# A change to a kernel

A Trainium2 kernel in Tile for eight cores. Each change is traced through the code before it is run; then its result is given, and at the end why.

## The inputs

From the reference program:

~~~python
kernel_name = 'mk_seq_preln_d1_jaxref_r4_dba53b'
~~~

The reference program's inputs, by name, type and shape, before any split over the cores:

~~~text
L0_attn_hidden_states: bfloat16 [8, 1024, 256]
L0_attn_cos: bfloat16 [256, 16]
L0_attn_sin: bfloat16 [256, 16]
L0_attn_wq: bfloat16 [256, 256]
L0_attn_bq: bfloat16 [256]
L0_attn_wk: bfloat16 [256, 256]
L0_attn_wv: bfloat16 [256, 256]
L0_attn_bv: bfloat16 [256]
L0_attn_wo: bfloat16 [256, 256]
L0_attn_bo: bfloat16 [256]
L0_ffn_gate_w: bfloat16 [16, 256]
L0_ffn_Wg: bfloat16 [16, 512, 256]
L0_ffn_Wu: bfloat16 [16, 512, 256]
L0_ffn_Wd: bfloat16 [16, 256, 512]
L0_ffn_Ws_g: bfloat16 [512, 256]
L0_ffn_Ws_u: bfloat16 [512, 256]
L0_ffn_Ws_d: bfloat16 [256, 512]
~~~

## The kernel

This version passes the check below. Lines that stand in the diff are not repeated here, as marked.

~~~python
from concourse import mybir
import concourse.bass as bass
from concourse.kernels.custom_comms.mesh import tile_mesh_allgather_device
BF = mybir.dt.bfloat16
F32 = mybir.dt.float32
I32 = mybir.dt.int32
AF = mybir.ActivationFunctionType
OP = mybir.AluOpType
AX = mybir.AxisListType
PSUM = bass.MemoryType.PSUM
ALL = [list(range(8))]
EPS = 1e-5
# ... lines 13 to 18 stand in the diff
def kernel(tc, ins, outs):
    nc = tc.nc
    x_in = ins["L0_attn_hidden_states"]
    wtp_ = tc.tile_pool(name="wtp", bufs=1)
    wtp = wtp_.__enter__()
    const = tc.tile_pool(name="const", bufs=1)
    cp = const.__enter__()
    atc_ = tc.tile_pool(name="atc", bufs=1)
    ac = atc_.__enter__()
# ... lines 28 to 80 stand in the diff
    x1 = cp.tile([128, NT, 256], F32, name="x1")
    h2 = cp.tile([128, NT, 256], BF, name="h2")
# ... lines 83 to 88 stand in the diff
            for k in range(2):
                nc.sync.dma_start(dst[:, k, e0:e0 + n, :].rearrange("p e f -> p (e f)"), src[:, k * 128:(k + 1) * 128], transpose=True)
        for k in range(4):
            nc.sync.dma_start(wTd[:, k, e0:e0 + n, :].rearrange("p e f -> p (e f)"), wd[:, k * 128:(k + 1) * 128], transpose=True)
    def layernorm(pool, src, t0, n, tag):
        st_ = pool.tile([128, n, 6], F32, name=f"st_{tag}", tag=f"st{n}")
        mv = pool.tile([128, n, 2], F32, name=f"mv_{tag}", tag=f"mv{n}")
        for i in range(n):
            nc.vector.bn_stats(st_[:, i, :], src[:, t0 + i, :])
            nc.vector.bn_aggr(mv[:, i, :], st_[:, i, :])
        rs = pool.tile([128, n], F32, name=f"rs_{tag}", tag=f"rs{n}")
        nc.scalar.activation(rs[:], mv[:, :, 1], AF.Ln, bias=epsb[:])
        nc.scalar.activation(rs[:], rs[:], AF.Exp, scale=-0.5)
        return mv, rs
    tri = cp.tile([128, 128], BF, name="tri")
    onesb = cp.tile([128, 128], BF, name="onesb")
    iot = cp.tile([128, 128], BF, name="iot")
    grp = cp.tile([128, 8, 16], BF, name="grp")
    jp1 = cp.tile([128, 1], F32, name="jp1")
    def routing_consts():
        nc.gpsimd.memset(tri[:], 1.0)
        nc.gpsimd.affine_select(out=tri[:], in_=tri[:], compare_op=OP.is_ge, fill=0.0, base=0,
                                pattern=[[1, 128]], channel_multiplier=-1)
        nc.gpsimd.memset(onesb[:], 1.0)
        iot_i = ac.tile([128, 128], I32, name="iot_i")
        nc.gpsimd.iota(iot_i[:], pattern=[[1, 128]], base=1, channel_multiplier=0)
        nc.gpsimd.tensor_copy(iot[:], iot_i[:])
        grp1 = ac.tile([128, 16], F32, name="grp1")
        nc.vector.tensor_reduce(grp1[:], idf[:].rearrange("p (j e) -> p e j", e=16), AX.X, OP.add)
        nc.gpsimd.tensor_copy(grp[:], grp1[:].unsqueeze(1).broadcast_to([128, 8, 16]))
        jw_i = ac.tile([128, 8, 16], I32, name="jw_i")
        nc.gpsimd.iota(jw_i[:], pattern=[[1, 8], [0, 16]], base=1, channel_multiplier=0)
        jw = ac.tile([128, 128], F32, name="jw")
        nc.gpsimd.tensor_copy(jw[:], jw_i[:].rearrange("p j e -> p (j e)"))
        nc.gpsimd.tensor_tensor(jw[:], jw[:], idf[:], op=OP.mult)
        nc.vector.tensor_reduce(jp1[:], jw[:], AX.X, OP.add)
    with tc.tile_pool(name="att", bufs=1) as ap_, tc.tile_pool(name="pp", bufs=4) as ppool, \
            tc.tile_pool(name="wk", bufs=2) as wk, tc.tile_pool(name="wk1", bufs=1) as wk1, \
            tc.tile_pool(name="sc", bufs=2, space=PSUM) as scp, \
            tc.tile_pool(name="avp", bufs=1, space=PSUM) as avp, \
            tc.tile_pool(name="misc", bufs=1, space=PSUM) as mp:
        def misc(dt=F32):
            return mp.tile([128, 512 if dt == F32 else 1024], dt, name="m_f" if dt == F32 else "m_b", tag="m")
        xn = ap_.tile([128, NT, 256], BF, name="xn")
        xT = ap_.tile([128, 2, 1024], BF, name="xT")
        qT = [ap_.tile([128, 1024], BF, name=f"qT{g}") for g in range(4)]
# ... lines 135 to 149 stand in the diff
                nc.vector.tensor_copy(xT[:, 1, hf * 512:(hf + 1) * 512], tp[:, 512:1024])
            else:
                nc.vector.tensor_copy(xT[:, :, hf * 512:(hf + 1) * 512], tp[:].rearrange("p (k n) -> p k n", k=2))
        def proj_mm(ps, nm, g, hf):
# ... lines 154 to 274 stand in the diff
                while n and queue:
                    (g, kt, h), p, i = queue.pop(0)
                    n -= 1
                    if kt == 0 and h == 0:
                        cur[g] = avp.tile([128, 512], F32, name="av", tag="av")
                    o = cur[g]
# ... lines 281 to 291 stand in the diff
                v = tr[:, 0:512].rearrange("p (q h d) -> p q h d", q=4, h=4)
                rc = wk.tile([128, 4, 4, 1], F32, name="rc", tag="rc")
                nc.vector.reciprocal(rc[:], v[:, :, :, 16:17])
                nc.vector.tensor_tensor(att[:, qh * 4:qh * 4 + 4, g * 64:(g + 1) * 64].rearrange("p q (h d) -> p q h d", d=16),
                                        v[:, :, :, 0:16], rc[:].broadcast_to([128, 4, 4, 16]), op=OP.mult)
            n3 = (len(tiles) + 2) // 3
            for T in range(n3):
                part = tiles[3 * T:3 * T + 3]
                s = scp.tile([128, 3, 512], F32, name="s", tag="s")
                for i, (g, kt, h) in enumerate(part):
                    nc.tensor.matmul(s[:, i, :], lhsT=kT[g][h * 32:h * 32 + 32, kt * 128:(kt + 1) * 128],
                                     rhs=qT[g][h * 32:h * 32 + 32, qh * 512:(qh + 1) * 512], start=True, stop=True)
                p = ppool.tile([128, 3, 512], BF, name="p", tag="p")
# ... lines 305 to 327 stand in the diff
            tc.tile_pool(name="psB", bufs=1, space=PSUM) as pb:
        whl = mo.tile([128, NT, 16, 2], BF, name="whl")
        nc.gpsimd.tensor_copy(whl[:, :, :, 0], st[:])
        nc.gpsimd.tensor_tensor(whl[:, :, :, 1], st[:], whl[:, :, :, 0], op=OP.subtract)
        srp_ = tc.tile_pool(name="srp", bufs=1)
        srp = srp_.__enter__()
        st8 = srp.tile([128, NT, 8, 16], F32, name="st8")
        nc.vector.tensor_copy(st8[:], st[:].unsqueeze(2).broadcast_to([128, NT, 8, 16]))
        se = srp.tile([128, 1024], F32, name="se")
        for hf in range(2):
            sep = pa.tile([128, 512], F32, name="sep", tag="x")
            for i in range(4):
                nc.tensor.transpose(sep[:, i * 128:(i + 1) * 128], st8[:, hf * 4 + i].rearrange("p j e -> p (j e)"), idf[:])
            nc.scalar.copy(se[:, hf * 512:(hf + 1) * 512], sep[:])
        rm = mo.tile([128, 1], F32, name="rm")
        nc.vector.tensor_reduce(rm[:], se[:], AX.X, OP.max)
        stepw = mo.tile([128, SEARCH], F32, name="stepw")
        for i in range(SEARCH):
            nc.vector.tensor_scalar(stepw[:, i:i + 1], rm[:], 1.001 * 9.0 ** -(i + 1), None, op0=OP.mult)
        lo = mo.tile([128, 1], F32, name="lo0")
        nc.vector.memset(lo[:], 0.0)
        junk = srp.tile([128, 1024], BF, name="junk")
        x2 = x1
        def ffn_gu(e, rhs_of_k, n):
            hT = mw.tile([128, 4, 128], BF, name="hT", tag="hT")
            gp = pa.tile([128, 4, 128], F32, name="gp", tag="gp")
            up = pa.tile([128, 4, 128], F32, name="up", tag="up")
            for ft in range(4):
                for dst, j in ((gp, 0), (up, 1)):
                    for k in range(2):
                        nc.tensor.matmul(dst[:, ft, :], lhsT=(wTg, wTu)[j][:, k, e, ft * 128:ft * 128 + 128],
                                         rhs=rhs_of_k(k), start=(k == 0), stop=(k == 1))
            gg = mw.tile([128, 4, 128], BF, name="gg", tag="gg")
            nc.scalar.activation(gg[:], gp[:], AF.Gelu)
            nc.vector.tensor_tensor(hT[:], gg[:], up[:], op=OP.mult)
            return hT
        def ffn_down(e, hT, ps):
# ... lines 365 to 371 stand in the diff
        for i in range(SEARCH):
            thr = mw.tile([128, 1], F32, name="thr", tag="thr")
            nc.vector.scalar_tensor_tensor(thr[:], jp1[:], stepw[:, i:i + 1], lo[:], op0=OP.mult, op1=OP.add)
            cnt = mw.tile([128, 1], F32, name="cnt", tag="cnt")
            nc.vector.tensor_scalar(junk[:], se[:], thr[:], None, op0=OP.is_ge, op1=OP.add, accum_out=cnt[:])
            ind = mw.tile([128, 1], BF, name="ind", tag="ind")
            nc.vector.tensor_scalar(ind[:], cnt[:], CAP - 0.5, None, op0=OP.is_ge)
            nn = pb.tile([128, 1], F32, name="nn", tag="sp")
            nc.tensor.matmul(nn[:], lhsT=grp[:].rearrange("p j e -> p (j e)"), rhs=ind[:], start=True, stop=True)
            lo2 = mw.tile([128, 1], F32, name="lo2", tag="lo2")
            nc.vector.scalar_tensor_tensor(lo2[:], nn[:], stepw[:, i:i + 1], lo[:], op0=OP.mult, op1=OP.add)
            lo = lo2
            if i < 8:
                shared(i)
        tb = mo.tile([16, 128], F32, name="tb")
        nc.vector.tensor_copy(tb[:], lo[0:16, :].broadcast_to([16, 128]))
        tps = pb.tile([128, 16], F32, name="tps", tag="sp")
        nc.tensor.transpose(tps[:], tb[:], idf[0:16, 0:16])
        mask = mo.tile([128, NT, 16], BF, name="mask")
        nc.vector.tensor_tensor(mask[:], st[:], tps[:].unsqueeze(1).broadcast_to([128, NT, 16]), op=OP.is_ge)
        csm = pa.tile([128, NT, 16], F32, name="csm", tag="x")
        nc.tensor.matmul(csm[:].rearrange("p t e -> p (t e)"), lhsT=tri[:], rhs=mask[:].rearrange("p t e -> p (t e)"),
                         start=True, stop=False, skip_group_check=True)
        for t in range(NT - 1):
            nc.tensor.matmul(csm[:, t + 1:, :], lhsT=onesb[:], rhs=mask[:, t:t + 1, :].broadcast_to([128, NT - 1 - t, 16]),
                             start=False, stop=(t == NT - 2), skip_group_check=True)
        slot = mo.tile([128, NT, 16], F32, name="slot")
        nc.vector.tensor_tensor(slot[:], csm[:], mask[:], op=OP.mult)
        srp_.__exit__(None, None, None)
        exq_ = tc.tile_pool(name="exq", bufs=1)
        exq = exq_.__enter__()
        selT = exq.tile([128, NE, 1024], BF, name="selT")
        eo = exq.tile([128, NE, 256], BF, name="eo")
        for e in range(NE):
            sel = mw.tile([128, NT, 128], BF, name="sel", tag="sel")
            for t in range(NT):
                eng = nc.gpsimd if t in (3, 7) else nc.vector
                eng.tensor_scalar(sel[:, t, :], iot[:], slot[:, t, e:e + 1], None, op0=OP.is_equal)
            xp = pa.tile([128, 512], F32, name="xp", tag="x")
            for k in range(2):
                for t in range(NT):
                    nc.tensor.matmul(xp[:, k * 128:(k + 1) * 128], lhsT=h2[:, t, k * 128:(k + 1) * 128], rhs=sel[:, t, :],
                                     start=(t == 0), stop=(t == NT - 1))
            for t in range(NT):
                nc.tensor.matmul(xp[:, 256:258], lhsT=sel[:, t, :], rhs=whl[:, t, e, :], start=(t == 0), stop=(t == NT - 1))
            xk = mw.tile([128, 2, 128], BF, name="xk", tag="xk")
            nc.scalar.copy(xk[:].rearrange("p k n -> p (k n)"), xp[:, 0:256])
            wc = mw.tile([128, 1], F32, name="wc", tag="wc")
            nc.vector.tensor_reduce(wc[:], xp[:, 256:258], AX.X, OP.add)
            sp = pb.tile([128, 1024], BF, name="sp", tag="sp")
            for t in range(NT):
                nc.tensor.transpose(sp[:, t * 128:(t + 1) * 128], sel[:, t, :], idb[:])
            nc.vector.tensor_copy(selT[:, e, :], sp[:])
            hT = ffn_gu(e + 1, lambda k: xk[:, k, :], 128)
            ps = pb.tile([128, 256], F32, name="dp", tag="dp")
            ffn_down(e + 1, hT, ps[:])
            nc.scalar.activation(eo[:, e, :], ps[:], AF.Copy, scale=wc[:])
        y = mo.tile([128, NT, 256], BF, name="y")
        for t in range(NT):
            ps = pa.tile([128, 256], F32, name="yp", tag="x")
            for e in range(NE):
                nc.tensor.matmul(ps[:], lhsT=selT[:, e, t * 128:(t + 1) * 128], rhs=eo[:, e, :], start=(e == 0), stop=(e == NE - 1))
            nc.vector.tensor_tensor(y[:, t, :], ps[:], x2[:, t, :], op=OP.add)
        every = wtp.tile([128, 8, 2048], BF, name="every", offset=0)
        tile_mesh_allgather_device(tc, every[:], y[:].rearrange("p t d -> p (t d)"), "R p f -> S p R f", replica_groups=ALL)
        for r in range(8):
            nc.sync.dma_start(outs[0][r].rearrange("(t p) d -> p t d", p=128), every[:, r, :].rearrange("p (t d) -> p t d", t=NT))
        exq_.__exit__(None, None, None)
    const.__exit__(None, None, None)
    wtp_.__exit__(None, None, None)
~~~

## The check

Each version is built for the chip and then run in the instruction-level simulator with its race detector on. The run must end, and the outputs must be finite and agree with the reference within bounds. A version can fail by a data race, a semaphore race, a deadlock, NaN or inf, wrong values, a read of memory that it has not written, or a refusal by the build. The simulator fills memory that was never written with NaN and refuses most reads of bytes that still belong to an earlier tile. Tile gives a tile its slot at its first write; tiles of one tag take their slots in the order in which the code first writes them, while other ready work may be reordered; a deadlock over slots is found when the kernel is built.

## Change 1, to the kernel above

~~~diff
--- before.py
+++ after.py
@@ -13,6 +13,7 @@
 NT = 8
 NE = 16
 CAP = 128
+SAFE = 60.0
 SEARCH = 9
 def input_shard_spec():
     return {"L0_attn_hidden_states": (("core_a", "core_b", "hbm"), None, None)}
@@ -28,53 +29,66 @@
     nc.scalar.preload_act_table_set("natural_log_exp_and_others")
     x_sb = ac.tile([128, NT, 256], BF, name="x_sb")
     xr = x_in[0].rearrange("(t p) d -> p t d", p=128)
-    for i in range(4):
-        nc.sync.dma_start(x_sb[:, 2 * i:2 * i + 2, :], xr[:, 2 * i:2 * i + 2, :])
-    wraw = {}
-    for nm in ("wk", "wq", "wv", "wo"):
-        t = ac.tile([128, 2, 256], BF, name=f"{nm}_sb")
-        nc.scalar.dma_start(t[:], ins["L0_attn_" + nm][:, :].rearrange("(k p) n -> p k n", p=128))
-        wraw[nm] = t
-    brow = ac.tile([1, 2, 256], BF, name="brow")
-    nc.scalar.dma_start(brow[:, 0, :], ins["L0_attn_bq"][:].unsqueeze(0))
+    wraw = {nm: ac.tile([128, 2, 256], BF, name=f"{nm}_sb") for nm in ("wk", "wq", "wv", "wo")}
+    def load_w(eng, nm):
+        eng.dma_start(wraw[nm][:], ins["L0_attn_" + nm][:, :].rearrange("(k p) n -> p k n", p=128))
+    brow = ac.tile([1, 256], BF, name="brow")
     cs_sb = ac.tile([128, 2, 2, 16], BF, name="cs_sb")
+    bv_bc = ac.tile([128, 256], BF, name="bv_bc")
+    bo_row = ac.tile([1, 256], BF, name="bo_row")
+    gw_sb = ac.tile([16, 256], BF, name="gw_sb")
+    nc.sync.dma_start(x_sb[:, 0:2, :], xr[:, 0:2, :])
+    nc.scalar.dma_start(x_sb[:, 2:4, :], xr[:, 2:4, :])
+    load_w(nc.sync, "wk")
+    load_w(nc.scalar, "wq")
+    nc.gpsimd.dma_start(brow[:], ins["L0_attn_bq"][:].unsqueeze(0))
+    nc.sync.dma_start(x_sb[:, 4:8, :], xr[:, 4:8, :])
+    load_w(nc.sync, "wv")
+    nc.sync.dma_start(bv_bc[:], ins["L0_attn_bv"][:].partition_broadcast(128))
     nc.sync.dma_start(cs_sb[:, 0], ins["L0_attn_cos"][:, :].rearrange("(t p) d -> p t d", p=128))
     nc.sync.dma_start(cs_sb[:, 1], ins["L0_attn_sin"][:, :].rearrange("(t p) d -> p t d", p=128))
-    bv_bc = ac.tile([128, 256], BF, name="bv_bc")
-    nc.sync.dma_start(bv_bc[:], ins["L0_attn_bv"][:].partition_broadcast(128))
-    bo_bc = ac.tile([128, 256], BF, name="bo_bc")
-    nc.sync.dma_start(bo_bc[:], ins["L0_attn_bo"][:].partition_broadcast(128))
-    gw_sb = ac.tile([16, 256], BF, name="gw_sb")
+    load_w(nc.sync, "wo")
+    nc.sync.dma_start(bo_row[:], ins["L0_attn_bo"][:].unsqueeze(0))
     nc.sync.dma_start(gw_sb[:], ins["L0_ffn_gate_w"][:, :])
-    wpad = {}
-    for nm in ("wk", "wq"):
-        wpad[nm] = ac.tile([128, 2, 16, 32], BF, name=f"{nm}_pad")
-        nc.vector.memset(wpad[nm][:], 0.0)
     idf = cp.tile([128, 128], F32, name="idf")
     nc.gpsimd.memset(idf[:], 0.0)
     nc.gpsimd.affine_select(out=idf[:], in_=idf[:], compare_op=OP.not_equal, fill=1.0, base=0,
                             pattern=[[-1, 128]], channel_multiplier=1)
     idb = cp.tile([128, 128], BF, name="idb")
     nc.gpsimd.tensor_copy(idb[:], idf[:])
-    bpad = ac.tile([1, 2, 16, 32], BF, name="bpad")
-    nc.vector.memset(bpad[:], 0.0)
-    nc.vector.memset(bpad[:, 1, :, 16:17], 1.0)
+    epsb = cp.tile([128, 1], F32, name="epsb")
+    nc.vector.memset(epsb[:], EPS)
     one1 = ac.tile([1, 1], BF, name="one1")
     nc.vector.memset(one1[:], 1.0)
-    epsb = cp.tile([128, 1], F32, name="epsb")
-    nc.vector.memset(epsb[:], EPS)
+    wpad = {}
+    for nm in ("wk", "wq"):
+        wpad[nm] = ac.tile([128, 2, 16, 32], BF, name=f"{nm}_pad")
+        nc.vector.memset(wpad[nm][:], 0.0)
+    bpad = ac.tile([1, 20, 32], BF, name="bpad")
+    nc.gpsimd.memset(bpad[:], 0.0)
+    nc.gpsimd.memset(bpad[:, 16:20, 16:17], 1.0)
     vA = ac.tile([128, NT, 16, 32], BF, name="vA")
-    nc.vector.memset(vA[:, :, :, 16:32], 0.0)
-    nc.vector.memset(vA[:, :, :, 16:17], 1.0)
+    nc.gpsimd.memset(vA[:, :, :, 16:32], 0.0)
+    nc.gpsimd.memset(vA[:, :, :, 16:17], 1.0)
     csp = ac.tile([128, 2, 2, 4, 32], BF, name="csp")
-    nc.vector.memset(csp[:, 0], 1.0)
-    nc.vector.memset(csp[:, 1], 0.0)
     rot = ac.tile([128, 4, 32], BF, name="rot")
-    nc.gpsimd.memset(rot[:], 0.0)
-    nc.gpsimd.affine_select(out=rot[:, :, 0:8], in_=rot[:, :, 0:8], compare_op=OP.not_equal, fill=-1.0,
-                            base=-8, pattern=[[-32, 4], [-1, 8]], channel_multiplier=1)
-    nc.gpsimd.affine_select(out=rot[:, :, 8:16], in_=rot[:, :, 8:16], compare_op=OP.not_equal, fill=1.0,
-                            base=0, pattern=[[-32, 4], [-1, 8]], channel_multiplier=1)
+    blk4 = ac.tile([128, 4], BF, name="blk4")
+    def late_consts():
+        nc.gpsimd.memset(rot[:], 0.0)
+        nc.gpsimd.affine_select(out=rot[:, :, 0:8], in_=rot[:, :, 0:8], compare_op=OP.not_equal, fill=-1.0,
+                                base=-8, pattern=[[-32, 4], [-1, 8]], channel_multiplier=1)
+        nc.gpsimd.affine_select(out=rot[:, :, 8:16], in_=rot[:, :, 8:16], compare_op=OP.not_equal, fill=1.0,
+                                base=0, pattern=[[-32, 4], [-1, 8]], channel_multiplier=1)
+        nc.gpsimd.memset(csp[:, 0], 1.0)
+        nc.gpsimd.memset(csp[:, 1], 0.0)
+        for a in range(2):
+            for t in range(2):
+                nc.gpsimd.tensor_copy(csp[:, a, t, :, 0:16], cs_sb[:, a, t, :].unsqueeze(1).broadcast_to([128, 4, 16]))
+        nc.gpsimd.memset(blk4[:], 1.0)
+        nc.gpsimd.affine_select(out=blk4[:], in_=blk4[:], compare_op=OP.is_ge, fill=0.0, base=0,
+                                pattern=[[-32, 4]], channel_multiplier=1)
+        nc.gpsimd.affine_select(out=blk4[:], in_=blk4[:], compare_op=OP.is_ge, fill=0.0, base=31,
+                                pattern=[[32, 4]], channel_multiplier=-1)
     wTg = wtp.tile([128, 2, 17, 512], BF, name="wTg", offset=0)
     wTu = wtp.tile([128, 2, 17, 512], BF, name="wTu", offset=2 * 17 * 1024)
     wTd = wtp.tile([128, 4, 17, 256], BF, name="wTd", offset=4 * 17 * 1024)
@@ -83,6 +97,8 @@
     h2T = cp.tile([128, 2, 1024], BF, name="h2T")
     gwT = cp.tile([128, 2, 16], BF, name="gwT")
     st = cp.tile([128, NT, 16], F32, name="stk")
+    gS = cp.tile([128, 4, 512], BF, name="gS")
+    uS = cp.tile([128, 4, 512], BF, name="uS")
     def load_weights(names, e0, n):
         wg, wu, wd = names
         for dst, src in ((wTg, wg), (wTu, wu)):
@@ -135,15 +151,19 @@
         kT = [ap_.tile([128, 1024], BF, name=f"kT{g}") for g in range(4)]
         bcol = ap_.tile([128, 2, 4], F32, name="bcol")
         csT = ap_.tile([128, 2, 256], BF, name="csT")
-        def ln1(hf, first):
+        nmax = ap_.tile([128, 2, 4, 4], F32, name="nmax")
+        flag = ap_.tile([1, 1], I32, name="flag")
+        att = xn
+        def ln1(hf):
             mv, rs = layernorm(wk, x_sb, hf * 4, 4, f"a{hf}")
             for i in range(4):
                 t = hf * 4 + i
                 nc.vector.tensor_scalar(xn[:, t, :], x_sb[:, t, :], mv[:, i, 0:1], rs[:, i:i + 1],
                                         op0=OP.subtract, op1=OP.mult)
+        def ln1_tr(hf, first=False):
             tp = misc(BF)
-            for i in range(4):
-                for k in range(2):
+            for k in range(2):
+                for i in range(4):
                     nc.tensor.transpose(tp[:, k * 512 + i * 128:k * 512 + (i + 1) * 128], xn[:, hf * 4 + i, k * 128:(k + 1) * 128], idb[:])
             if first:
                 nc.scalar.copy(xT[:, 0, hf * 512:(hf + 1) * 512], tp[:, 0:512])
@@ -154,121 +174,141 @@
             for k in range(2):
                 nc.tensor.matmul(ps, lhsT=wpad[nm][:, k, 4 * g:4 * g + 4, :].rearrange("p h d -> p (h d)"),
                                  rhs=xT[:, k, hf * 512:(hf + 1) * 512], start=(k == 0), stop=(k == 1))
-        def proj(dst, nm, a, g, hf):
+        def proj(g, a, hf):
+            dst, nm = ((qT[g], "wq"), (kT[g], "wk"))[a]
             ps = misc()
             proj_mm(ps[:], nm, g, hf)
             nc.vector.tensor_scalar(dst[:, hf * 512:(hf + 1) * 512], ps[:], bcol[:, a, g:g + 1], None, op0=OP.add)
-        def rope(dst):
-            ps = misc()
-            nc.tensor.matmul(ps[:, 0:256], lhsT=rot[:].rearrange("p h d -> p (h d)"), rhs=dst[:, 768:1024], start=True, stop=True)
-            t1 = wk.tile([128, 256], BF, name="t1", tag="t1")
-            t2 = wk.tile([128, 256], BF, name="t2", tag="t2")
-            nc.vector.tensor_tensor(t1[:], dst[:, 768:1024], csT[:, 0, :], op=OP.mult)
-            nc.vector.tensor_tensor(t2[:], ps[:, 0:256], csT[:, 1, :], op=OP.mult)
-            nc.vector.tensor_tensor(dst[:, 768:1024], t1[:], t2[:], op=OP.add)
-        def project(g):
-            for dst, nm, a in ((kT[g], "wk", 1), (qT[g], "wq", 0)):
-                for hf in range(2):
-                    proj(dst, nm, a, g, hf)
-                rope(dst)
-        def vproj(t):
-            ps = misc()
-            for k in range(2):
-                nc.tensor.matmul(ps[:, 0:256], lhsT=xT[:, k, t * 128:(t + 1) * 128], rhs=wraw["wv"][:, k, :], start=(k == 0), stop=(k == 1))
-            nc.vector.tensor_tensor(vA[:, t, :, 0:16], ps[:, 0:256].rearrange("p (h d) -> p h d", d=16),
-                                    bv_bc[:].rearrange("p (h d) -> p h d", d=16), op=OP.add)
-        nc.vector.tensor_copy(bpad[:, 0, :, 0:16], brow[:, 0, :].rearrange("p (h d) -> p h d", d=16))
-        for nm in ("wk", "wq"):
-            nc.gpsimd.tensor_copy(wpad[nm][:, :, :, 0:16], wraw[nm][:].rearrange("p k (h d) -> p k h d", d=16))
-        m = misc()
-        for a in range(2):
-            for g in range(4):
-                nc.tensor.matmul(m[:, a * 4 + g:a * 4 + g + 1], lhsT=bpad[:, a, 4 * g:4 * g + 4, :].rearrange("p h d -> p (h d)"),
-                                 rhs=one1[:], start=True, stop=True)
-        nc.vector.tensor_copy(bcol[:].rearrange("p a g -> p (a g)"), m[:, 0:8])
-        ln1(0, True)
-        ps0 = scp.tile([128, 3, 512], F32, name="s", tag="s")
-        proj_mm(ps0[:, 0, :], "wk", 0, 0)
-        proj_mm(ps0[:, 1, :], "wq", 0, 0)
-        nc.vector.tensor_scalar(kT[0][:, 0:512], ps0[:, 0, :], bcol[:, 1, 0:1], None, op0=OP.add)
-        nc.scalar.activation(qT[0][:, 0:512], ps0[:, 1, :], AF.Identity, bias=bcol[:, 0, 0:1])
-        def second_half():
-            ln1(1, False)
-            for a in range(2):
-                for t in range(2):
-                    nc.gpsimd.tensor_copy(csp[:, a, t, :, 0:16], cs_sb[:, a, t, :].unsqueeze(1).broadcast_to([128, 4, 16]))
-            proj(kT[0], "wk", 1, 0, 1)
-            proj(qT[0], "wq", 0, 0, 1)
+        def cs_tr():
             mb = misc(BF)
             for a in range(2):
                 for t in range(2):
                     nc.tensor.transpose(mb[:, a * 256 + t * 128:a * 256 + t * 128 + 128],
                                         csp[:, a, t].rearrange("p h d -> p (h d)"), idb[:])
             nc.vector.tensor_copy(csT[:].rearrange("p a n -> p (a n)"), mb[:, 0:512])
-            rope(kT[0])
-            rope(qT[0])
-            for t in range(8):
-                vproj(t)
-        def small_prep():
+        def rope(g, a):
+            dst = (qT, kT)[a][g]
+            ps = misc()
+            nc.tensor.matmul(ps[:, 0:256], lhsT=rot[:].rearrange("p h d -> p (h d)"), rhs=dst[:, 768:1024], start=True, stop=True)
+            t1 = wk.tile([128, 256], BF, name="t1", tag="t1")
+            t2 = wk.tile([128, 256], BF, name="t2", tag="t2")
+            nc.vector.tensor_tensor(t2[:], ps[:, 0:256], csT[:, 1, :], op=OP.mult)
+            nc.vector.tensor_tensor(t1[:], dst[:, 768:1024], csT[:, 0, :], op=OP.mult)
+            nc.vector.tensor_tensor(dst[:, 768:1024], t1[:], t2[:], op=OP.add)
+        def vproj(t0):
+            ps = misc()
+            for i in range(2):
+                for k in range(2):
+                    nc.tensor.matmul(ps[:, i * 256:(i + 1) * 256], lhsT=xT[:, k, (t0 + i) * 128:(t0 + i + 1) * 128], rhs=wraw["wv"][:, k, :],
+                                     start=(k == 0), stop=(k == 1))
+            nc.vector.tensor_tensor(vA[:, t0:t0 + 2, :, 0:16], ps[:].rearrange("p (t h d) -> p t h d", t=2, d=16),
+                                    bv_bc[:].rearrange("p (h d) -> p h d", d=16).unsqueeze(1).broadcast_to([128, 2, 16, 16]), op=OP.add)
+        def gate_prep():
             mb = misc(BF)
             for k in range(2):
                 nc.tensor.transpose(mb[:, k * 16:k * 16 + 16], gw_sb[:, k * 128:(k + 1) * 128], idb[0:16, 0:16])
             nc.vector.tensor_copy(gwT[:].rearrange("p k e -> p (k e)"), mb[:, 0:32])
-        att = xn
-        def post_attn(qh):
-            aT = wk1.tile([128, 2, 512], BF, name="aT", tag="aT")
-            mb = misc(BF)
-            for i in range(4):
-                for k in range(2):
-                    nc.tensor.transpose(mb[:, k * 512 + i * 128:k * 512 + i * 128 + 128],
-                                        att[:, qh * 4 + i, k * 128:(k + 1) * 128], idb[:])
-            nc.vector.tensor_copy(aT[:].rearrange("p k n -> p (k n)"), mb[:])
-            for i2 in range(2):
+        sqs = {}
+        def square(g, a):
+            sq = wk.tile([128, 1024], BF, name="sq", tag="sq")
+            src = (qT, kT)[a][g]
+            nc.gpsimd.tensor_tensor(sq[:], src[:], src[:], op=OP.mult)
+            sqs[(g, a)] = sq
+        def norms(g, a):
+            sq = sqs.pop((g, a))
+            ps = misc()
+            for t in range(8):
+                nc.tensor.matmul(ps[:, t * 4:t * 4 + 4], lhsT=sq[:, t * 128:(t + 1) * 128], rhs=blk4[:], start=True, stop=True)
+            nc.vector.tensor_reduce(nmax[:, a, g, :], ps[:, 0:32].rearrange("p (t h) -> p h t", h=4), AX.X, OP.max)
+        def set_flag():
+            ps = misc()
+            for a in range(2):
+                nc.tensor.transpose(ps[0:16, a * 128:(a + 1) * 128], nmax[:, a].rearrange("p g h -> p (g h)"), idf[:])
+            n2 = wk1.tile([16, 2], F32, name="n2", tag="n2")
+            nc.vector.tensor_reduce(n2[:], ps[0:16, 0:256].rearrange("p (a n) -> p a n", a=2), AX.X, OP.max)
+            pr = wk1.tile([16, 1], F32, name="pr", tag="pr")
+            nc.vector.tensor_tensor(pr[:], n2[:, 0:1], n2[:, 1:2], op=OP.mult)
+            un = wk1.tile([16, 1], BF, name="un", tag="un")
+            nc.vector.tensor_scalar(un[:], pr[:], (4.0 * SAFE) ** 2, None, op0=OP.is_le)
+            ps2 = misc()
+            nc.tensor.matmul(ps2[0:1, 0:1], lhsT=un[:], rhs=one16[:], start=True, stop=True)
+            nc.vector.tensor_copy(flag[:], ps2[0:1, 0:1])
+        one16 = ap_.tile([16, 1], BF, name="one16")
+        nc.gpsimd.memset(one16[:], 1.0)
+        one128 = ap_.tile([1, 128], BF, name="one128")
+        nc.gpsimd.memset(one128[:], 1.0)
+        def post_pieces(qh):
+            h2l = wk1.tile([128, 4, 256], BF, name="h2l", tag="h2l")
+            tl = {}
+            def a_tr():
+                aT = tl["aT"] = wk1.tile([128, 2, 512], BF, name="aT", tag="aT")
+                mb = misc(BF)
+                for i in range(4):
+                    for k in range(2):
+                        nc.tensor.transpose(mb[:, k * 512 + i * 128:k * 512 + i * 128 + 128],
+                                            att[:, qh * 4 + i, k * 128:(k + 1) * 128], idb[:])
+                nc.vector.tensor_copy(aT[:].rearrange("p k n -> p (k n)"), mb[:])
+            def wo(i2):
                 ps = misc()
                 for i in range(2):
                     tt = i2 * 2 + i
                     for k in range(2):
-                        nc.tensor.matmul(ps[:, i * 256:(i + 1) * 256], lhsT=aT[:, k, tt * 128:(tt + 1) * 128],
-                                         rhs=wraw["wo"][:, k, :], start=(k == 0), stop=(k == 1))
+                        nc.tensor.matmul(ps[:, i * 256:(i + 1) * 256], lhsT=tl["aT"][:, k, tt * 128:(tt + 1) * 128],
+                                         rhs=wraw["wo"][:, k, :], start=(k == 0), stop=False)
+                    nc.tensor.matmul(ps[:, i * 256:(i + 1) * 256], lhsT=one128[:], rhs=bo_row[:], start=False, stop=True)
                 t0 = qh * 4 + i2 * 2
                 nc.vector.tensor_tensor(x1[:, t0:t0 + 2, :].rearrange("p t d -> p (t d)"), ps[:],
-                                        x1[:, t0:t0 + 2, :].rearrange("p t d -> p (t d)"), op=OP.add)
-            mv, rs = layernorm(wk, x1, qh * 4, 4, f"b{qh}")
-            h2l = wk1.tile([128, 4, 256], BF, name="h2l", tag="h2l")
-            h2lT = wk1.tile([128, 2, 512], BF, name="h2lT", tag="aT")
-            for i in range(4):
-                t = qh * 4 + i
-                hf = wk.tile([128, 256], F32, name="hf", tag="hf")
-                nc.vector.tensor_scalar(hf[:], x1[:, t, :], mv[:, i, 0:1], rs[:, i:i + 1], op0=OP.subtract, op1=OP.mult)
-                nc.vector.tensor_copy(h2[:, t, :], hf[:])
-                nc.gpsimd.tensor_tensor(h2l[:, i, :], hf[:], h2[:, t, :], op=OP.subtract)
-            for src, so, dst, do in ((h2, qh * 4, h2T, qh * 512), (h2l, 0, h2lT, 0)):
+                                        x_sb[:, t0:t0 + 2, :].rearrange("p t d -> p (t d)"), op=OP.add)
+            def ln2():
+                mv, rs = layernorm(wk, x1, qh * 4, 4, f"b{qh}")
+                for i in range(4):
+                    t = qh * 4 + i
+                    hf = wk.tile([128, 256], F32, name="hf", tag="hf")
+                    nc.vector.tensor_scalar(hf[:], x1[:, t, :], mv[:, i, 0:1], rs[:, i:i + 1], op0=OP.subtract, op1=OP.mult)
+                    nc.vector.tensor_copy(h2[:, t, :], hf[:])
+                    nc.gpsimd.tensor_tensor(h2l[:, i, :], hf[:], h2[:, t, :], op=OP.subtract)
+            def h_tr(src, so, dst, do):
+                if dst is None:
+                    dst = tl["lo"] = wk1.tile([128, 2, 512], BF, name="h2lT", tag="aT")
                 mb = misc(BF)
                 for i in range(4):
                     for k in range(2):
                         nc.tensor.transpose(mb[:, k * 512 + i * 128:k * 512 + i * 128 + 128],
                                             src[:, so + i, k * 128:(k + 1) * 128], idb[:])
                 nc.vector.tensor_copy(dst[:, :, do:do + 512], mb[:].rearrange("p (k n) -> p k n", k=2))
-            ps = misc()
-            lg = ps[:, 0:64].rearrange("p (t e) -> p t e", e=16)
-            for i in range(4):
-                n = 0
-                for src, o in ((h2T, qh * 512), (h2lT, 0)):
-                    for k in range(2):
-                        nc.tensor.matmul(lg[:, i, :], lhsT=src[:, k, o + i * 128:o + (i + 1) * 128], rhs=gwT[:, k, :],
-                                         start=(n == 0), stop=(n == 3))
-                        n += 1
-            sth = st[:, qh * 4:qh * 4 + 4, :]
-            mx = wk.tile([128, 4, 1], F32, name="mx", tag="mx")
-            nc.vector.tensor_reduce(mx[:, :, 0], lg, AX.X, OP.max)
-            nc.vector.tensor_tensor(sth, lg, mx[:].broadcast_to([128, 4, 16]), op=OP.subtract)
-            nc.scalar.activation(sth, sth, AF.Exp)
-            sm = wk.tile([128, 4, 1], F32, name="sm", tag="sm")
-            nc.vector.tensor_reduce(sm[:, :, 0], sth, AX.X, OP.add)
-            nc.vector.reciprocal(sm[:], sm[:])
-            nc.vector.tensor_tensor(sth, sth, sm[:].broadcast_to([128, 4, 16]), op=OP.mult)
-        def attention(qh, groups, side, scp=scp, avp=avp):
-            tiles = [(g, kt, h) for g in groups for kt in range(8) for h in range(4)]
+            def route():
+                ps = misc()
+                lg = ps[:, 0:64].rearrange("p (t e) -> p t e", e=16)
+                for i in range(4):
+                    n = 0
+                    for src, o in ((h2T, qh * 512), (tl["lo"], 0)):
+                        for k in range(2):
+                            nc.tensor.matmul(lg[:, i, :], lhsT=src[:, k, o + i * 128:o + (i + 1) * 128], rhs=gwT[:, k, :],
+                                             start=(n == 0), stop=(n == 3))
+                            n += 1
+                sth = st[:, qh * 4:qh * 4 + 4, :]
+                mx = wk.tile([128, 4, 1], F32, name="mx", tag="mx")
+                nc.vector.tensor_reduce(mx[:, :, 0], lg, AX.X, OP.max)
+                nc.vector.tensor_tensor(sth, lg, mx[:].broadcast_to([128, 4, 16]), op=OP.subtract)
+                nc.scalar.activation(sth, sth, AF.Exp)
+                sm = wk.tile([128, 4, 1], F32, name="sm", tag="sm")
+                nc.vector.tensor_reduce(sm[:, :, 0], sth, AX.X, OP.add)
+                nc.vector.reciprocal(sm[:], sm[:])
+                nc.vector.tensor_tensor(sth, sth, sm[:].broadcast_to([128, 4, 16]), op=OP.mult)
+            return [a_tr, lambda: wo(0), lambda: wo(1), ln2, lambda: h_tr(h2, qh * 4, h2T, qh * 512),
+                    lambda: h_tr(h2l, 0, None, 0), route]
+        def shared_gu(j, ft):
+            ps = misc()
+            for k in range(2):
+                nc.tensor.matmul(ps[:], lhsT=(wTg, wTu)[j][:, k, 0, ft * 128:ft * 128 + 128], rhs=h2T[:, k, 0:512],
+                                 start=(k == 0), stop=(k == 1))
+            nc.vector.tensor_copy((gS, uS)[j][:, ft, :], ps[:])
+        def warm():
+            ps = misc()
+            nc.tensor.matmul(ps[:], lhsT=idb[:], rhs=xT[:, 0, 0:512], start=True, stop=True)
+        tails = []
+        def attention(qh, side, last):
+            tiles = [(g, kt, h) for g in range(4) for kt in range(8) for h in range(4)]
             queue = []
             cur = {}
             def av_step(n):
@@ -281,11 +321,11 @@
                     nc.tensor.matmul(o[h * 32:(h + 1) * 32, :], lhsT=vA[:, kt, 4 * g + h, :], rhs=p[:, i, :],
                                      start=(kt == 0), stop=(kt == 7))
                     if kt == 7 and h == 3:
-                        finish(g, o)
+                        osb = wk.tile([128, 512], BF, name="osb", tag="osb")
+                        nc.vector.tensor_copy(osb[:], o[:])
+                        tails.append(lambda: finish(g, osb))
                         break
-            def finish(g, o):
-                osb = wk.tile([128, 512], BF, name="osb", tag="osb")
-                nc.vector.tensor_copy(osb[:], o[:])
+            def finish(g, osb):
                 tr = misc(BF)
                 for q in range(4):
                     nc.tensor.transpose(tr[:, q * 128:(q + 1) * 128], osb[:, q * 128:(q + 1) * 128], idb[:])
@@ -305,23 +345,94 @@
                 n = len(part)
                 nc.scalar.activation(p[:, 0:n, :], s[:, 0:n, :], AF.Exp, scale=0.25)
                 new = [(x, p, i) for i, x in enumerate(part)]
+                if tails:
+                    tails.pop(0)()
+                    late = True
+                else:
+                    late = False
                 av_step(4)
                 queue.extend(new)
-                for f in side.get(T, ()):
+                fs = side.get(T, ())
+                for f in fs:
                     f()
+                if not fs and not late:
+                    warm()
             while queue:
                 av_step(4)
-        def resid():
-            nc.gpsimd.tensor_tensor(x1[:], x_sb[:], bo_bc[:].unsqueeze(1).broadcast_to([128, NT, 256]), op=OP.add)
-        attention(0, (0, 1), {0: [second_half], 2: [lambda: project(1)], 5: [lambda: project(2)], 9: [lambda: project(3)],
-                              12: [small_prep, resid]})
+            if last:
+                while tails:
+                    tails.pop(0)()
+        def two_halves(side0, extra):
+            attention(0, side0, False)
+            pp = post_pieces(0)
+            at = (4, 6, 7, 8, 14, 16, 18)
+            side1 = {t: [f] for t, f in zip(at, pp)}
+            t = 20
+            for ft in range(4):
+                for j in range(2):
+                    side1[t] = [lambda j=j, ft=ft: shared_gu(j, ft)]
+                    t += 1
+            for t, f in extra.items():
+                side1[t] = [f]
+            attention(1, side1, True)
+            for f in post_pieces(1):
+                f()
+        late_consts()
         load_weights((ins["L0_ffn_Ws_g"][:, :], ins["L0_ffn_Ws_u"][:, :], ins["L0_ffn_Ws_d"][:, :]), 0, 1)
         wflat = [ins["L0_ffn_" + nm][:, :, :].rearrange("e f d -> (e f) d") for nm in ("Wg", "Wu", "Wd")]
         for i in range(4):
             load_weights((wflat[0][i * 2048:(i + 1) * 2048, :], wflat[1][i * 2048:(i + 1) * 2048, :], wflat[2][i * 1024:(i + 1) * 1024, :]), 1 + 4 * i, 4)
-        attention(0, (2, 3), {})
-        attention(1, (0, 1, 2, 3), {3: [lambda: post_attn(0), routing_consts]})
-        post_attn(1)
+        with tc.manual_schedule(engines={mybir.EngineType.PE, mybir.EngineType.DVE}):
+            m = misc()
+            nc.gpsimd.tensor_copy(bpad[:, 0:16, 0:16], brow[:].rearrange("p (h d) -> p h d", d=16))
+            for nm in ("wk", "wq"):
+                nc.gpsimd.tensor_copy(wpad[nm][:, :, :, 0:16], wraw[nm][:].rearrange("p k (h d) -> p k h d", d=16))
+            ln1(0)
+            for a in range(2):
+                for g in range(4):
+                    nc.tensor.matmul(m[:, a * 4 + g:a * 4 + g + 1], lhsT=bpad[:, (16 if a else 4 * g):(20 if a else 4 * g + 4), :].rearrange("p h d -> p (h d)"),
+                                     rhs=one1[:], start=True, stop=True)
+            nc.scalar.copy(bcol[:].rearrange("p a g -> p (a g)"), m[:, 0:8])
+            ln1_tr(0, True)
+            ps0 = scp.tile([128, 3, 512], F32, name="s", tag="s")
+            proj_mm(ps0[:, 0, :], "wk", 0, 0)
+            proj_mm(ps0[:, 1, :], "wq", 0, 0)
+            nc.vector.tensor_scalar(kT[0][:, 0:512], ps0[:, 0, :], bcol[:, 1, 0:1], None, op0=OP.add)
+            nc.scalar.activation(qT[0][:, 0:512], ps0[:, 1, :], AF.Identity, bias=bcol[:, 0, 0:1])
+            ln1(1)
+            Q, K = 0, 1
+            plan = [lambda: vproj(0), lambda: ln1_tr(1), lambda: proj(0, K, 1), lambda: vproj(2), cs_tr, lambda: rope(0, K),
+                    lambda: vproj(4), lambda: proj(1, K, 0), lambda: proj(1, Q, 0), lambda: vproj(6), lambda: proj(1, K, 1),
+                    lambda: proj(2, K, 0), lambda: rope(1, K), lambda: proj(2, Q, 0), lambda: proj(2, K, 1),
+                    lambda: proj(3, K, 0), lambda: rope(2, K), lambda: proj(3, Q, 0), lambda: proj(3, K, 1),
+                    lambda: proj(0, Q, 1), lambda: rope(3, K), lambda: proj(1, Q, 1), lambda: rope(0, Q), lambda: proj(2, Q, 1),
+                    lambda: rope(1, Q), lambda: proj(3, Q, 1), lambda: rope(2, Q), gate_prep, lambda: rope(3, Q)]
+            side0 = {t: [f] for t, f in enumerate(plan)}
+            def at(t, f):
+                side0.setdefault(t, []).append(f)
+            seq = [(g, K) for g in range(4)] + [(g, Q) for g in range(4)]
+            for (g, a), ts, tn in zip(seq, (12, 18, 29, 30, 32, 34, 36, 37), (29, 30, 32, 34, 36, 37, 39, 41)):
+                at(tn, lambda g=g, a=a: norms(g, a))
+                at(ts, lambda g=g, a=a: square(g, a))
+            two_halves(side0, {2: set_flag, 30: routing_consts})
+        safe = nc.values_load(flag[0:1, 0:1], min_val=0, max_val=16)
+        with tc.If(safe < 16):
+            for g in range(4):
+                for qt in range(8):
+                    aug = wk.tile([128, 4, 32], BF, name="aug", tag="aug")
+                    nc.vector.memset(aug[:], 0.0)
+                    for h in range(4):
+                        s = scp.tile([128, 3, 512], F32, name="s", tag="s")
+                        for kh in range(2):
+                            nc.tensor.matmul(s[:, kh, :], lhsT=qT[g][h * 32:h * 32 + 32, qt * 128:(qt + 1) * 128],
+                                             rhs=kT[g][h * 32:h * 32 + 32, kh * 512:(kh + 1) * 512], start=True, stop=True)
+                        rmx = wk.tile([128, 1], F32, name="rmx", tag="rmx")
+                        nc.vector.tensor_reduce(rmx[:], s[:, 0:2, :].rearrange("p a n -> p (a n)"), AX.X, OP.max)
+                        nc.vector.tensor_scalar(aug[:, h, 16:17], rmx[:], -1.0, None, op0=OP.mult)
+                    mb = misc(BF)
+                    nc.tensor.transpose(mb[:, 0:128], aug[:].rearrange("p h d -> p (h d)"), idb[:])
+                    nc.vector.tensor_tensor(qT[g][:, qt * 128:(qt + 1) * 128], qT[g][:, qt * 128:(qt + 1) * 128], mb[:, 0:128], op=OP.add)
+            two_halves({}, {})
     atc_.__exit__(None, None, None)
     with tc.tile_pool(name="moe", bufs=1) as mo, tc.tile_pool(name="mw", bufs=2) as mw, \
             tc.tile_pool(name="psA", bufs=2, space=PSUM) as pa, \
@@ -365,7 +476,13 @@
             for fk in range(4):
                 nc.tensor.matmul(ps, lhsT=hT[:, fk, :], rhs=wTd[:, fk, e, :], start=(fk == 0), stop=(fk == 3))
         def shared(t):
-            hT = ffn_gu(0, lambda k: h2T[:, k, t * 128:(t + 1) * 128], 128)
+            if t < 4:
+                hT = mw.tile([128, 4, 128], BF, name="hT", tag="hT")
+                gg = mw.tile([128, 4, 128], BF, name="gg", tag="gg")
+                nc.scalar.activation(gg[:], gS[:, :, t * 128:(t + 1) * 128], AF.Gelu)
+                nc.vector.tensor_tensor(hT[:], gg[:], uS[:, :, t * 128:(t + 1) * 128], op=OP.mult)
+            else:
+                hT = ffn_gu(0, lambda k: h2T[:, k, t * 128:(t + 1) * 128], 128)
             ps = pb.tile([128, 256], F32, name="dp", tag="dp")
             ffn_down(0, hT, ps[:])
             nc.vector.tensor_tensor(x2[:, t, :], ps[:], x1[:, t, :], op=OP.add)
~~~

### Trace

1. The diff, in order.
 - `SAFE` is added.
 - Loads are spread over the queues. `brow` becomes [1,256], `bo_bc` becomes `bo_row`, `bpad` becomes [1,20,32]. The `vA` memsets move to gpsimd, and `late_consts` and `blk4` are new.
 - `gS` and `uS` are added, [128,4,512] bf16, in `cp`.
 - `ln1` is split, and `nmax` and `flag` are new.
 - `second_half` and `project` are replaced by `proj`, `rope`, `vproj(t0)` (two key tiles per call), `square`, `norms` and `set_flag`. All use misc tag "m", a single slot.
 - `post_attn` becomes seven pieces, and `shared_gu`, `warm` and `tails` are new.
 - `finish` is deferred by one trip.
 - A `plan` by trip number, `manual_schedule` for PE and DVE, and an `If` fallback are added.
 - `shared(t)` for t < 4 reads `gS` and `uS`.

2. Space.
 - wtp: 3 x 34816 = 104448.
 - cp: x1 8192, h2 4096, h2T 4096, gS and uS 8192, the rest 2432, so 27008.
 - atc: about 26880 (x_sb 4096, wraw 4096, wpad 4096, vA 8192, bpad 1280, csp 1024, the rest 4096).
 - att: 26080. pp: 4 x 3072 = 12288.
 - wk: 2 x 5696 = 11392, `sq` and `aug` included. wk1: 4192.
 - The sum is 212288. The Trainium skill's SBUF page leaves about 208 KiB usable, which is 212992. It fits by a few hundred bytes.

3. Bias matmul. With a=1 the slice is `bpad[:, 16:20]`, four 32-wide blocks with 1.0 at column 16. This is the former row 1. The gpsimd memsets and the copy from `brow` precede the read, and Tile orders them. Closed.

4. Does the lambda `tails.append(lambda: finish(g, osb))` bind late? `g` and `osb` are locals of one `av_step` call, which breaks right after the append, so each call has its own pair. `finish` belongs to its own `attention` call, so `qh` is right as well. The tail left by `attention(0)` runs at trip 0 of `attention(1)`, ahead of `a_tr` at trip 4. It holds.

5. Does any key or query arrive after the score matmul that needs it? Tile index = 32g + 4kt + h, three per trip, 43 trips.
 - Group 0, kt=4 is index 16, trip 5: `proj(0, K, 1)` ran at trip 2.
 - Group 0, kt=6 is index 24, trip 8: `rope(0, K)` ran at trip 5.
 - Group 1 starts at index 32, trip 10: its first halves are at trips 7 and 8. Its kt=6 is index 56, trip 18, with the rope at trip 12.
 - Group 2 starts at trip 21: its last key piece is `rope(2, K)` at trip 16.
 - Group 3 starts at trip 32: `rope(3, K)` is at trip 20.
 - The second query halves are complete by trip 28, before `attention(1)`.
 Every score operand has its writer first.

6. Does any value arrive after the AV matmul that needs it? Order inside a trip: scores, exp, a possible tail, `av_step(4)`, `queue.extend(new)`, then `for f in fs: f()`. So side work at trip T is issued after the AV work of trip T.
 - Trip 0: the queue is empty. Indices 0,1,2 are appended, then `vproj(0)` writes `vA[:, 0:2, :, 0:16]`.
 - Trip 1: `av_step` pops 0,1,2 (kt=0), then appends 3,4,5. `ln1_tr(1)` runs.
 - Trip 2: pops 3 (kt=0) and 4,5 (kt=1), then appends 6,7,8. `proj(0, K, 1)` runs.
 - Trip 3: pops 6,7 (kt=1) and 8. Index 8 is kt = 8//4 = 2, h = 0. The matmul takes `lhsT=vA[:, kt, 4 * g + h, :]`, which is `vA[:, 2, 0, 0:32]`. Only after it does plan entry 3, `vproj(2)`, write `vA[:, 2:4, :, 0:16]`.

7. Is there another writer of `vA[:, 2, 0, 0:16]` before that? The only earlier writes are `nc.gpsimd.memset(vA[:, :, :, 16:32], 0.0)`, the 1.0 in column 16, and `vproj(0)` on key tiles 0 and 1. Columns 0:16 of key tile 2 are therefore unwritten. The old code ran all eight `vproj` calls in `second_half` at trip 0, so the same `av_step` order did no harm there.

8. Could Tile move the write ahead of the read? Dependencies follow code order: the read comes first and the later write becomes a write-after-read. PE and DVE are also under `manual_schedule`, in code order. So the AV matmul runs before `vproj(2)` on every schedule.

9. The same lateness recurs. Index 16 (kt=4) enters at trip 5 and is popped at trip 6, while `vproj(4)` is plan entry 6, after it. Index 24 (kt=6) enters at trip 8 and is popped at trip 9, while `vproj(6)` is entry 9. Three head reads, one per late pair, take bytes that hold NaN in the simulator. The sums in `av` for group 0, head 0 would carry it.

10. Remaining places.
 - `sq` has two slots. At trip 29 `norms(0, K)` is listed before `square(2, K)`, and the same order holds at 30, 32, 34, 36 and 37, so no third tile is alive. No slot cycle.
 - `h2lT` shares tag "aT" with one slot. `wo(0)` and `wo(1)` finish reading `aT` in code order before `h_tr` writes it.
 - `wo` closes with `lhsT=one128[:], rhs=bo_row[:]`, contraction 1, written in time.
 - `avp` has one slot. The DVE copy into `osb` precedes the next group's first matmul in code order.
 - `side1` keys are 2, 4 to 18, 20 to 27 and 30, with no overwriting.
 - `gS` and `uS` are written at trips 20 to 27, before `shared`.
 - gpsimd touches no PSUM operand in the new lines.

11. Forecast. Space and slots hold, and no deadlock appears in the printed order. The AV matmul of index 8 reads value columns of key tile 2 that nothing has written yet, certain on every schedule. NaN downstream would only be its consequence, so the read of unwritten memory ranks first.

Verdict before the run: it reads memory that it has not written, or goes out of bounds (chance of passing: 5 in 100).

### Result

The version read memory that it had not written, or went out of bounds.

~~~text
concourse.bass_interp.WorkerFailure: Worker process crashed during simulation: 1 (exit code 1), 2 (exit code 1), 3 (exit code 1), 4 (exit code 1), 5 (exit code 1), 6 (exit code 1), 7 (exit code 1), 8 (exit code 1)
Worker 1 raised RuntimeError: Attempt to read data for sbuf tensor vA_145 (id: 23) accessed memory that's partially uninitialized
(The other workers' errors are in this exception's `raised`, and on stderr.)
~~~

## Trying a fix

Steps 6 and 9 found this. The message's partially uninitialized `vA_145` (id 23) on worker 1 is `vA`, whose columns 0:16 `plan` fills late. Entries 2, 5 and 8 must hold `vproj(2)`, `vproj(4)` and `vproj(6)`, since their first reads come at trips 3, 6 and 9.

~~~diff
--- before.py
+++ after.py
@@ -402,6 +402,6 @@
             ln1(1)
             Q, K = 0, 1
-            plan = [lambda: vproj(0), lambda: ln1_tr(1), lambda: proj(0, K, 1), lambda: vproj(2), cs_tr, lambda: rope(0, K),
-                    lambda: vproj(4), lambda: proj(1, K, 0), lambda: proj(1, Q, 0), lambda: vproj(6), lambda: proj(1, K, 1),
+            plan = [lambda: vproj(0), lambda: ln1_tr(1), lambda: vproj(2), lambda: proj(0, K, 1), cs_tr, lambda: vproj(4),
+                    lambda: rope(0, K), lambda: proj(1, K, 0), lambda: vproj(6), lambda: proj(1, Q, 0), lambda: proj(1, K, 1),
                     lambda: proj(2, K, 0), lambda: rope(1, K), lambda: proj(2, Q, 0), lambda: proj(2, K, 1),
                     lambda: proj(3, K, 0), lambda: rope(2, K), lambda: proj(3, Q, 0), lambda: proj(3, K, 1),
~~~

Each late `vproj` now precedes its first AV read. The displaced work stays in time: `proj(0, K, 1)` at 3 before scores at trip 5, `rope(0, K)` at 6 before trip 8, `proj(1, Q, 0)` at 9 before trip 10. `vproj(2)` needs only the first half of `xT`, and `vproj(4)` follows `ln1_tr(1)`. Tiles and space totals are unchanged. The remaining risk is a fault hidden later, chiefly in the `If` fallback or the bf16 `gS` path. Chance of passing: 86 in 100.

The patched version passed the check.

The run confirms that no value column of `vA` is read unwritten any more; the patched version was not run on a chip. The patch cures the fault by reordering six plan entries; no overlap or part of the change is given up. The cause's "must hold" is false: 2, 5 and 8 are the latest entries that will do, and an earlier one also serves if `ln1_tr(1)` precedes `vproj(4)` and `vproj(6)`. No other place needs mending.

## Why change 1 failed

Deciding rule, from the code and the check: a read issued before its only writer gets unwritten bytes, and Tile keeps the later write behind it. In the passing kernel `second_half` ran all eight `vproj` calls at trip 0, where `av_step` finds the queue empty. A chip would be harmed: by the code's order it would multiply whatever bytes lay there, unless the `If` fallback recomputes attention (not tried on a chip).

The trace in hindsight. Steps 6 and 7 decided it. Step 9 is false in "Three head reads, one per late pair" and stops short in "for group 0, head 0". Trip 3 pops 6, 7, 8: one late read. Trip 6 pops 15, 16, 17: two. Trip 9 pops 24, 25, 26: three. That makes six late reads, over heads 0, 1 and 2. Step 1 is false where it says that all the new functions use the misc tag: `square` takes no misc tile, only `sq` from `wk`. In step 10 "4 to 18" is too wide: those `side1` keys are 4, 6, 7, 8, 14, 16 and 18 only, and still none is overwritten. Step 8 partly rests on a guess about what `manual_schedule` does; code-order dependencies carry it alone. The space sum in step 2 recounts to 212288. The patched version passes with the same pools, tails and `sq` slots, which settles those doubts for the check.

To carry over. When producers once run together are spread over the trips of a software-pipelined loop, list for each the trip in which its first consumer is popped. Count the producer as late if it is issued in a later trip than that one, or in the same trip when the loop body issues side work after that consumer.
